# A change to a kernel

A Trainium2 kernel in Tile for eight cores. Each change is traced through the code before it is run; then its result is given, and at the end why.

## The inputs

From the reference program:

~~~python
kernel_name = 'mk_vit_tower_postln_d1_tok_img512_r4_b3beee'
~~~

The reference program's inputs, by name, type and shape, before any split over the cores:

~~~text
x: bfloat16 [128, 64, 64, 3]
L0_tok_conv_w: bfloat16 [16, 16, 15, 128]
L0_tok_conv_b: bfloat16 [128]
L0_tok_gamma: bfloat16 [128]
L0_tok_beta: bfloat16 [128]
L0_tok_dense_w: bfloat16 [128, 128]
L0_tok_dense_b: bfloat16 [128]
L0_attn_w_qkv: bfloat16 [384, 128]
L0_attn_w_o: bfloat16 [128, 128]
L0_ffn_Wr: bfloat16 [128, 4]
L0_ffn_br: bfloat16 [4]
L0_ffn_Wgate: bfloat16 [4, 128, 4]
L0_ffn_bgate: bfloat16 [4, 4]
L0_ffn_W1: bfloat16 [16, 128, 512]
L0_ffn_W3: bfloat16 [16, 128, 512]
L0_ffn_W2: bfloat16 [16, 512, 128]
~~~

## The kernel

This version passes the check below.

~~~python
from concourse import mybir
BF = mybir.dt.bfloat16
F16 = mybir.dt.float16
F32 = mybir.dt.float32
I32 = mybir.dt.int32
ALU = mybir.AluOpType
ACT = mybir.ActivationFunctionType
AX = mybir.AxisListType
def _tap(name, ap):
    pass
def input_shard_spec():
    return {"x": (("core_a", "core_b", "hbm"), None, None, None)}
def _compute(tc, ins, mine, sb, ps, done):
    nc = tc.nc
    V, S, G, T = nc.vector, nc.scalar, nc.gpsimd, nc.tensor
    def sbt(shape, dt, name):
        return sb.tile(shape, dt, name=name)
    x = ins["x"]
    cw4 = ins["L0_tok_conv_w"]
    cwh = cw4[:].rearrange("(h i) j s d -> h (i j) (s d)", h=2)
    X = sbt([128, 8 * 192], BF, "X")
    wt = sbt([128, 5, 2, 384], BF, "wt")
    wh = sbt([128, 2, 128], BF, "wh")
    Xr = sbt([128, 192], BF, "Xr")
    Xh = sbt([128, 4, 2, 64], BF, "Xh")
    warm = sbt([128, 128], BF, "warm")
    ident = sbt([128, 128], F32, "ident")
    tiny = sbt([128, 4], F32, "tiny")
    V.memset(ident[:], 1.0)
    V.memset(warm[:], 0.0)
    V.memset(wt[96:128, 3, 1, :], 0.0)
    V.memset(wt[0:32, 4, 0, :], 0.0)
    V.memset(wt[96:128, 1, :, :], 0.0)
    V.memset(wt[0:1, 2, :, :], 0.0)
    V.memset(wh[:], 0.0)
    V.memset(Xr[:], 0.0)
    V.memset(tiny[:], -0.5)
    nhalf = tiny[:, 0:1]
    V.memset(Xh[:], 0.0)
    V.memset(Xh[0:64, :, 0, 48:49], 1.0)
    def wide(n):
        return warm[:].unsqueeze(1).broadcast_to([128, n, 128])
    xh = x[:].rearrange("b (p h i) w c -> h (b p) (i w c)", p=4, h=2)
    xrow = x[:].rearrange("b i w c -> (b i) (w c)")
    def cslice(rows, cols):
        return cwh[:, rows, cols].rearrange("h p f -> p h f")
    nc.sync.dma_start(out=X[0:64, :], in_=xh[0])
    nc.scalar.dma_start(out=X[64:128, :], in_=xh[1])
    nc.sync.dma_start(out=wt[:, 0, :, :], in_=cslice(slice(0, 128), slice(0, 384)))
    nc.scalar.dma_start(out=wt[0:112, 3, :, :], in_=cslice(slice(16, 128), slice(1152, 1536)))
    nc.sync.dma_start(out=wt[16:128, 4, :, :], in_=cslice(slice(0, 112), slice(1536, 1920)))
    nc.scalar.dma_start(out=wt[0:112, 1, :, :], in_=cslice(slice(1, 113), slice(384, 768)))
    nc.sync.dma_start(out=wt[112:128, 3, 0, :], in_=cwh[1, 0:16, 1152:1536])
    nc.sync.dma_start(out=wt[0:16, 4, 1, :], in_=cwh[0, 112:128, 1536:1920])
    nc.sync.dma_start(out=wt[16:128, 2, :, :], in_=cslice(slice(15, 127), slice(768, 1152)))
    nc.sync.dma_start(out=wt[112:127, 1, :, :], in_=cslice(slice(113, 128), slice(384, 768)))
    nc.sync.dma_start(out=wt[1:16, 2, :, :], in_=cslice(slice(0, 15), slice(768, 1152)))
    qkvb = sbt([128, 3, 128], BF, "qkvb")
    nc.sync.dma_start(out=qkvb[:], in_=ins["L0_attn_w_qkv"][:].rearrange("(s o) i -> o s i", s=3))
    dwb = sbt([128, 128], BF, "dwb")
    nc.sync.dma_start(out=dwb[:], in_=ins["L0_tok_dense_w"][:])
    colb = sbt([128, 4], BF, "colb")
    for i, n in enumerate(("L0_tok_gamma", "L0_tok_beta", "L0_tok_dense_b")):
        nc.sync.dma_start(out=colb[:, i:i + 1], in_=ins[n][:].unsqueeze(1))
    wob = sbt([128, 128], BF, "wob")
    nc.sync.dma_start(out=wob[:], in_=ins["L0_attn_w_o"][:])
    wrb = sbt([128, 20], BF, "wrb")
    nc.sync.dma_start(out=wrb[:, 0:4], in_=ins["L0_ffn_Wr"][:])
    nc.sync.dma_start(out=wrb[:, 4:20].rearrange("d (g e) -> d g e", g=4), in_=ins["L0_ffn_Wgate"][:].rearrange("g d e -> d g e"))
    rbb = sbt([128, 20], BF, "rbb")
    nc.sync.dma_start(out=rbb[:, 0:4], in_=ins["L0_ffn_br"][:].unsqueeze(0).broadcast_to([128, 4]))
    nc.sync.dma_start(out=rbb[:, 4:20], in_=ins["L0_ffn_bgate"][:].rearrange("g e -> (g e)").unsqueeze(0).broadcast_to([128, 16]))
    w1 = sbt([128, 16, 512], BF, "w1")
    w3 = sbt([128, 16, 512], BF, "w3")
    w2 = sbt([128, 16, 512], BF, "w2")
    for q in range(4):
        e = slice(4 * q, 4 * q + 4)
        nc.sync.dma_start(out=w1[:, e, :], in_=ins["L0_ffn_W1"][e].rearrange("e p h -> p e h"))
        nc.sync.dma_start(out=w3[:, e, :], in_=ins["L0_ffn_W3"][e].rearrange("e p h -> p e h"))
        nc.sync.dma_start(out=w2[:, e, :], in_=ins["L0_ffn_W2"][e].rearrange("e (p k) d -> p e (k d)", k=4))
    S.activation(tiny[:, 1:2], tiny[:, 0:1], ACT.Exp)
    pi = sbt([128, 3], I32, "pi")
    G.iota(pi[:, 0:1], pattern=[[0, 1]], base=0, channel_multiplier=1)
    G.affine_select(out=ident[:], in_=ident[:], pattern=[[-1, 128]], compare_op=ALU.is_equal, fill=0.0, base=0, channel_multiplier=1)
    hm = sbt([128, 8, 16], F16, "hm")
    G.memset(hm[:], 1.0)
    G.affine_select(out=hm[:], in_=hm[:], pattern=[[-16, 8], [0, 16]], compare_op=ALU.is_ge, fill=0.0, base=0, channel_multiplier=1)
    G.affine_select(out=hm[:], in_=hm[:], pattern=[[16, 8], [0, 16]], compare_op=ALU.is_ge, fill=0.0, base=15, channel_multiplier=-1)
    nc.gpsimd.dma_start(out=Xr[1:64, :], in_=xrow[15:15 + 16 * 63:16, :])
    nc.gpsimd.dma_start(out=Xr[64:127, :], in_=xrow[16:16 + 16 * 63:16, :])
    for h in range(2):
        nc.gpsimd.dma_start(out=wh[64:112, h, :], in_=cw4[15 * h, :, 9 + 3 * h:12 + 3 * h, :])
    for h in range(2):
        nc.gpsimd.dma_start(out=wh[0:24, h, :], in_=cw4[h * 8:h * 8 + 8, 0, 3:6, :])
        nc.gpsimd.dma_start(out=wh[24:48, h, :], in_=cw4[h * 8:h * 8 + 8, 15, 6:9, :])
    nc.gpsimd.dma_start(out=wh[48:49, 0, :], in_=ins["L0_tok_conv_b"][:].unsqueeze(0))
    avg = sbt([128, 128], F32, "avg")
    G.memset(avg[:], 1.0 / 128)
    vx = sbt([128, 2, 2, 4, 96], F16, "vx")
    G.memset(vx[:], 0.0)
    hm32 = sbt([128, 8, 16], F32, "hm32")
    G.tensor_copy(hm32[:], hm[:])
    dq = sbt([128, 16], F32, "dq")
    def cols(ap):
        return ap.rearrange("p g (b r) -> p g b r", b=2)[:, :, :, 0:16]
    def win(ap, h):
        return ap[:, h // 2, 32 * (h % 2):32 * (h % 2) + 32]
    idb = sbt([128, 128], BF, "idb")
    V.tensor_copy(idb[:], ident[:])
    idh = sbt([128, 128], F16, "idh")
    pm = sbt([128, 4], F32, "pm")
    V.tensor_scalar(out=pi[:, 1:2], in0=pi[:, 0:1], scalar1=3, scalar2=None, op0=ALU.bitwise_and)
    V.tensor_scalar(out=pi[:, 2:3], in0=pi[:, 0:1], scalar1=15, scalar2=None, op0=ALU.bitwise_and)
    pf = sbt([128, 2], F32, "pf")
    V.tensor_copy(pf[:], pi[:, 1:3])
    V.tensor_scalar(out=pm[:, 0:1], in0=pf[:, 0:1], scalar1=0.5, scalar2=None, op0=ALU.is_gt)
    V.tensor_scalar(out=pm[:, 1:2], in0=pf[:, 0:1], scalar1=2.5, scalar2=None, op0=ALU.is_lt)
    V.tensor_scalar(out=pm[:, 2:3], in0=pf[:, 1:2], scalar1=14.5, scalar2=None, op0=ALU.is_lt)
    V.tensor_scalar(out=pm[:, 3:4], in0=pf[:, 1:2], scalar1=0.5, scalar2=None, op0=ALU.is_gt)
    wps = ps.tile([128, 512], F32, name="wps", tag="a")
    for _ in range(7):
        T.matmul(wps[:], warm[:], wide(4), start=True, stop=True)
    X4 = X[:].rearrange("p (i w c) -> p i w c", i=8, w=64)
    Xp = sbt([128, 4, 3, 128], BF, "Xp")
    for c in (0, 1, 2):
        dst = Xp[:, :, c, :].rearrange("p x (i j) -> p i x j", i=8)
        src = X4[:, :, :, c].rearrange("p i (x j) -> p i x j", x=4)
        (S.copy if c == 2 else V.tensor_copy)(dst, src)
    xT = sbt([128, 4, 2, 256], BF, "xT")
    def flip(c, bank, eng):
        xp = ps.tile([128, 4, 2, 64], BF, name="xp", tag=bank)
        for px in range(4):
            src = Xp[:, px, c, :] if c < 3 else Xh[:, px].rearrange("p a k -> p (a k)")
            T.transpose(xp[:, px].rearrange("k h b -> k (h b)"), src, idb[:])
        dst = xT[:, c].rearrange("k h (b x) -> k x h b", x=4)
        (V.tensor_copy if eng is V else S.copy)(dst, xp[:])
    flip(0, "e", V)
    flip(1, "f", S)
    flip(2, "g", V)
    V.tensor_copy(Xh[:, 1:4, 0, 0:24].rearrange("p x (i c) -> p x i c", c=3), X4[:, :, 15:63:16, :].rearrange("p i w c -> p w i c"))
    V.tensor_copy(Xh[:, 0:3, 0, 24:48].rearrange("p x (i c) -> p x i c", c=3), X4[:, :, 16:64:16, :].rearrange("p i w c -> p w i c"))
    for r in range(2):
        pr = slice(64 * r, 64 * r + 64)
        V.tensor_scalar(
            out=Xh[pr, :, 1, 0:48], in0=Xr[pr, :].rearrange("p (x k) -> p x k", x=4),
            scalar1=pm[pr, r:r + 1], scalar2=None, op0=ALU.mult)
    for s in (1, 2):
        V.tensor_scalar(out=wt[:, s], in0=wt[:, s], scalar1=pm[:, s + 1:s + 2], scalar2=None, op0=ALU.mult)
    V.tensor_copy(idh[:], ident[:])
    order = [(s, kt) for s in (0, 3, 4, 1, 2) for kt in range(6)]
    ys_ = [ps.tile([128, 128], F32, name="y", tag="ah"[t]) for t in range(2)]
    def conv():
        for n, (s, kt) in enumerate(order):
            if n % 6 == 0:
                for t in range(2):
                    for (s_, k_) in order[n:n + 6]:
                        T.matmul(ys_[t][:], xT[:, k_ // 2, k_ % 2, t * 128:t * 128 + 128], wt[:, s_, k_ % 2, (k_ // 2) * 128:(k_ // 2) * 128 + 128], start=(n == 0 and k_ == 0), stop=False)
                if n == 6:
                    flip(3, "e", S)
                    setup0()
        for t in range(2):
            for h in range(2):
                T.matmul(ys_[t][:], xT[:, 3, h, t * 128:t * 128 + 128], wh[:, h, :], start=False, stop=(h == 1))
    col = sbt([128, 4], F32, "col")
    dw = sbt([128, 128], F32, "dw")
    voT = sbt([128, 2, 128], F32, "voT")
    wqm = sbt([128, 8, 128], BF, "wqm")
    A = sbt([128, 8, 128], BF, "A")
    wr = sbt([128, 20], F32, "wr")
    rb = sbt([128, 20], F32, "rb")
    wrc = sbt([128, 20], F32, "wrc")
    big = sbt([128, 2, 128], F32, "big")
    hmf = sbt([128, 8], F32, "hmf")
    def setup0():
        V.tensor_copy(hmf[:], hm[:, :, 0])
        V.tensor_reduce(out=dq[:], in_=ident[:].rearrange("p (h q) -> p q h", h=8), axis=AX.X, op=ALU.add)
        for h in range(8):
            if h % 2:
                S.activation(wqm[:, h, :], qkvb[:, 0, :], ACT.Copy, scale=hmf[:, h:h + 1])
            else:
                V.tensor_scalar(out=wqm[:, h, :], in0=qkvb[:, 0, :], scalar1=hmf[:, h:h + 1], scalar2=None, op0=ALU.mult)
        S.copy(dw[:], dwb[:])
        S.copy(col[:, 0:3], colb[:, 0:3])
    def setup1():
        for g in range(2):
            ap_ = ps.tile([128, 4, 128], F32, name="ap_", tag="eg"[g])
            for h in range(4):
                T.matmul(ap_[:, h, :], wqm[:, 4 * g + h, :], qkvb[:, 1, :], start=True, stop=True)
            S.copy(A[:, 4 * g:4 * g + 4, :], ap_[:])
        wtp = ps.tile([128, 2, 128], BF, name="wtp", tag="e")
        T.transpose(wtp[:, 0, :], qkvb[:, 2, :], idb[:])
        T.transpose(wtp[:, 1, :], wob[:], idb[:])
        S.copy(voT[:], wtp[:])
    def wcopy():
        S.copy(wr[:], wrb[:])
        S.copy(rb[:], rbb[:])
    def wcent():
        wmp = ps.tile([128, 20], F32, name="wmp", tag="h")
        T.matmul(wmp[:], avg[:], wr[:], start=True, stop=True)
        V.tensor_tensor(out=wrc[:], in0=wr[:], in1=wmp[:], op=ALU.subtract)
    def preload():
        S.activation(tiny[:, 2:3], tiny[:, 0:1], ACT.Silu)
    def fill(n):
        idle = ps.tile([128, 256], F32, name="idle", tag="h" if "rr" in D[1] else "f")
        for _ in range(n):
            T.matmul(idle[:, 0:256], warm[:], wide(2), start=True, stop=True)
    def rstd(dst, mvt, eps):
        vv = sb.tile([128, 1], F32, name="vv", bufs=4)
        V.tensor_scalar(out=vv[:], in0=mvt[:, 1:2], scalar1=eps, scalar2=None, op0=ALU.add)
        G.tensor_tensor(out=dst, in0=vv[:], in1=nhalf, op=ALU.pow)
    h2h = sbt([128, 2, 128], F16, "h2h")
    h2T = sbt([128, 256], F16, "h2T")
    tw = sbt([128, 2, 16], F32, "tw")
    routed = set()
    begun = []
    banks = [dict(zip(
        ("y", "yp", "hp", "zp0", "zp1", "vp", "sc", "ptp", "rr", "rq", "cx", "lp", "h2p"), k))
        for k in ("acbdcbdcbacdc", "hghhgehgfegeg")]
    D = [{"y": ys_[t]} for t in range(2)]
    def w(t, name, shape, dt=F32):
        D[t][name] = sb.tile([128] + shape, dt, name=name, bufs=2)
        return D[t][name][:]
    def pw(t, name, shape, dt=F32):
        D[t][name] = ps.tile([128] + shape, dt, name=name, tag=banks[t][name])
        return D[t][name][:]
    def stats(t, src, k):
        V.bn_stats(out=w(t, "st" + k, [6]), in_=D[t][src][:])
    def aggr(t, k, eps):
        V.bn_aggr(out=w(t, "mv" + k, [2]), in_=D[t]["st" + k][:])
        rstd(w(t, "rs" + k, [1]), D[t]["mv" + k], eps)
    def norm1(t):
        d = D[t]
        mv, rs = d["mv1"], d["rs1"]
        yn = w(t, "yn", [128])
        if t == 0:
            V.tensor_scalar(out=yn, in0=d["y"][:], scalar1=mv[:, 0:1], scalar2=rs[:], op0=ALU.subtract, op1=ALU.mult)
        else:
            V.scalar_tensor_tensor(out=w(t, "nb", [1]), in0=mv[:, 0:1], scalar=-1.0, in1=rs[:], op0=ALU.mult, op1=ALU.mult)
            S.activation(yn, d["y"][:], ACT.Identity, scale=rs[:], bias=d["nb"][:])
        _tap("yn%d" % t, yn)
    def turn1(t):
        T.transpose(pw(t, "yp", [128]), D[t]["yn"][:], ident[:])
    def affine(t):
        yT, yp = w(t, "yT", [128]), D[t]["yp"][:]
        if t == 0:
            V.tensor_scalar(out=yT, in0=yp, scalar1=col[:, 0:1], scalar2=col[:, 1:2], op0=ALU.mult, op1=ALU.add)
        else:
            S.activation(yT, yp, ACT.Identity, scale=col[:, 0:1], bias=col[:, 1:2])
    def dense(t):
        T.matmul(pw(t, "hp", [128]), dw[:], D[t]["yT"][:], start=True, stop=True)
    def bias16(t):
        hTb, hp = w(t, "hTb", [128], BF), D[t]["hp"][:]
        if t == 0:
            V.tensor_scalar(out=hTb, in0=hp, scalar1=col[:, 2:3], scalar2=None, op0=ALU.add)
        else:
            S.activation(hTb, hp, ACT.Identity, bias=col[:, 2:3], scale=1.0)
    def bias32(t):
        S.activation(w(t, "hT", [128]), D[t]["hp"][:], ACT.Identity, bias=col[:, 2:3], scale=1.0)
        _tap("hT%d" % t, D[t]["hT"][:])
    def zmm(t, g):
        zp = pw(t, "zp%d" % g, [4, 8, 16])
        for h in range(4):
            T.matmul(zp[:, h].rearrange("p i q -> p (i q)"), A[:, 4 * g + h, :], D[t]["hTb"][:], start=True, stop=True)
    def zcopy(t, g):
        Zs = w(t, "Zs", [8, 8, 16], BF) if g == 0 else D[t]["Zs"][:]
        (V.tensor_copy if g else S.copy)(Zs[:, :, 4 * g:4 * g + 4, :].rearrange("p i h q -> p h i q"), D[t]["zp%d" % g][:])
    def scores(t):
        sc = pw(t, "sc", [8, 16])
        for i in range(8):
            T.matmul(sc[:, i, :], D[t]["Zs"][:, i].rearrange("p h q -> p (h q)"), D[t]["hTb"][:, i * 16:(i + 1) * 16], start=True, stop=True)
    def values(t):
        T.matmul(pw(t, "vp", [128]), D[t]["hT"][:], voT[:, 0, :], start=True, stop=True)
    def vsplit(t, k):
        vph = D[t]["vp"][:].rearrange("p (g b v) -> p g b v", g=4, b=2)
        if k == 0:
            S.copy(cols(vx[:, t, 0]), vph)
        else:
            V.tensor_tensor(out=cols(vx[:, t, 1]), in0=vph, in1=cols(vx[:, t, 0]), op=ALU.subtract)
    def rowmax(t):
        V.tensor_reduce(out=w(t, "mx", [8]), in_=D[t]["sc"][:], axis=AX.X, op=ALU.max)
    def submax(t):
        V.tensor_tensor(out=w(t, "sm_", [8, 16]), in0=D[t]["sc"][:], in1=D[t]["mx"][:].unsqueeze(2).broadcast_to([128, 8, 16]), op=ALU.subtract)
    def expo(t):
        S.activation(w(t, "pe", [8, 16], F16), D[t]["sm_"][:], ACT.Exp, scale=0.25)
    def turn2(t):
        T.transpose(pw(t, "ptp", [128], F16), D[t]["pe"][:].rearrange("p i k -> p (i k)"), idh[:])
    def ptcopy(t):
        S.copy(w(t, "pt", [8, 16], F16), D[t]["ptp"][:].rearrange("p (h q) -> p h q", h=8))
    def resid(t, k):
        if k == 0:
            T.matmul(pw(t, "rr", [128]), D[t]["hT"][:], ident[:], start=True, stop=False, skip_group_check=True)
        else:
            T.matmul(pw(t, "rq", [128]), ident[:], D[t]["hT"][:], start=True, stop=False, skip_group_check=True)
    def zsum(t):
        V.tensor_reduce(out=w(t, "z", [8]), in_=D[t]["pe"][:], axis=AX.X, op=ALU.add)
    def zinv(t):
        V.reciprocal(w(t, "rz", [8]), D[t]["z"][:])
        G.tensor_tensor(
            out=w(t, "Dz", [8, 16]), in0=D[t]["rz"][:].unsqueeze(2).broadcast_to([128, 8, 16]),
            in1=dq[:].unsqueeze(1).broadcast_to([128, 8, 16]), op=ALU.mult)
    def spread(t, g):
        PT = w(t, "PT", [8, 8, 16], F16) if g == 0 else D[t]["PT"][:]
        V.tensor_tensor(
            out=PT[:, 4 * g:4 * g + 4], in0=D[t]["pt"][:, 4 * g:4 * g + 4, :].unsqueeze(2).broadcast_to([128, 4, 8, 16]),
            in1=hm[:].unsqueeze(1).broadcast_to([128, 4, 8, 16]), op=ALU.mult)
    def mix(t, g):
        cx = pw(t, "cx", [2, 128]) if g == 0 else D[t]["cx"][:]
        for h in range(4 * g, 4 * g + 4):
            r = slice(32 * (h // 2), 32 * (h // 2) + 32)
            for k in range(2):
                T.matmul(cx[r, 0, :], win(vx[:, t, k], h), D[t]["PT"][:, h].rearrange("p i q -> p (i q)"), start=(h % 2 + k == 0), stop=(h % 2 + k == 2), skip_group_check=True, tile_position=(0, r.start))
    def zmat(t):
        T.matmul(D[t]["cx"][:, 1, :], hm32[:].rearrange("p h q -> p (h q)"), D[t]["Dz"][:].rearrange("p i q -> p (i q)"), start=True, stop=True, skip_group_check=True)
    def zcol(t):
        S.copy(w(t, "rzT", [128]), D[t]["cx"][:, 1, :])
    def ctx(t):
        V.tensor_tensor(out=w(t, "ct", [128]), in0=D[t]["cx"][:, 0, :], in1=D[t]["rzT"][:], op=ALU.mult)
    def outp(t, k):
        if k == 0:
            T.matmul(D[t]["rr"][:], D[t]["ct"][:], voT[:, 1, :], start=False, stop=True, skip_group_check=True)
        else:
            T.matmul(D[t]["rq"][:], voT[:, 1, :], D[t]["ct"][:], start=False, stop=True, skip_group_check=True)
    def rcopy(t):
        S.copy(w(t, "rT", [128]), D[t]["rq"][:])
    def logit(t):
        T.matmul(pw(t, "lp", [20]), D[t]["rT"][:], wrc[:], start=True, stop=True)
    def norm2(t):
        V.tensor_scalar(out=h2h[:, t, :], in0=D[t]["rr"][:], scalar1=D[t]["mv2"][:, 0:1], scalar2=D[t]["rs2"][:], op0=ALU.subtract, op1=ALU.mult)
    def turn3(t):
        T.transpose(pw(t, "h2p", [128], F16), h2h[:, t, :], idh[:])
        S.copy(h2T[:, t * 128:t * 128 + 128], D[t]["h2p"][:])
    def route(t):
        def n(name, shape=(5, 4)):
            return sb.tile([128] + list(shape), F32, name=name, bufs=2)
        def b4(ap):
            return ap.unsqueeze(2).broadcast_to([128, 5, 4])
        lg = n("lg")
        V.scalar_tensor_tensor(
            out=lg[:].rearrange("p g k -> p (g k)"), in0=D[t]["lp"][:], scalar=D[t]["rs2"][:], in1=rb[:], op0=ALU.mult, op1=ALU.add)
        _tap("lg%d" % t, lg[:].rearrange("p g k -> p (g k)"))
        yield
        m1 = n("m1", (5,))
        V.tensor_reduce(out=m1[:], in_=lg[:], axis=AX.X, op=ALU.max)
        yield
        Ls = n("Ls")
        V.tensor_tensor(out=Ls[:], in0=lg[:], in1=b4(m1[:]), op=ALU.subtract)
        th = n("th")
        S.activation(th[:], Ls[:], ACT.Tanh, scale=0.5)
        yield
        i1 = n("i1")
        V.tensor_scalar(out=i1[:], in0=Ls[:], scalar1=0.0, scalar2=None, op0=ALU.is_ge)
        yield
        dn = n("dn")
        V.tensor_scalar(out=dn[:], in0=th[:], scalar1=-1.0, scalar2=1.0, op0=ALU.mult, op1=ALU.add)
        yield
        rdn = n("rdn")
        V.reciprocal(rdn[:], dn[:])
        yield
        ee = n("ee")
        V.scalar_tensor_tensor(out=ee[:], in0=th[:], scalar=1.0, in1=rdn[:], op0=ALU.add, op1=ALU.mult)
        yield
        e2 = n("e2")
        V.scalar_tensor_tensor(out=e2[:], in0=i1[:], scalar=-2.0, in1=ee[:], op0=ALU.mult, op1=ALU.add)
        sm = n("sm", (5,))
        V.tensor_reduce(out=sm[:], in_=ee[:], axis=AX.X, op=ALU.add)
        yield
        m2 = n("m2", (5,))
        V.tensor_reduce(out=m2[:], in_=e2[:], axis=AX.X, op=ALU.max)
        u = n("u", (5,))
        V.tensor_scalar(out=u[:], in0=sm[:], scalar1=0.9, scalar2=-1.0, op0=ALU.mult, op1=ALU.add)
        q1 = n("q1", (5,))
        V.tensor_scalar(out=q1[:], in0=sm[:], scalar1=1e-9, scalar2=1.0, op0=ALU.mult, op1=ALU.add)
        yield
        ac = n("ac", (5,))
        V.tensor_tensor(out=ac[:], in0=u[:], in1=m2[:], op=ALU.is_ge)
        i2 = n("i2")
        V.tensor_tensor(out=i2[:], in0=e2[:], in1=b4(m2[:]), op=ALU.is_equal)
        yield
        m2a = n("m2a", (5,))
        V.tensor_tensor(out=m2a[:], in0=ac[:], in1=m2[:], op=ALU.mult)
        yield
        den = n("den", (5,))
        V.tensor_tensor(out=den[:], in0=m2a[:], in1=q1[:], op=ALU.add)
        a2 = n("a2")
        V.tensor_tensor(out=a2[:], in0=i2[:], in1=b4(m2a[:]), op=ALU.mult)
        yield
        rd = n("rd", (5,))
        V.reciprocal(rd[:], den[:])
        a12 = n("a12")
        V.tensor_tensor(out=a12[:], in0=a2[:], in1=i1[:], op=ALU.add)
        yield
        aw = n("aw")
        V.tensor_tensor(out=aw[:], in0=a12[:], in1=b4(rd[:]), op=ALU.mult)
        yield
        V.scalar_tensor_tensor(
            out=tw[:, t, :].rearrange("p (g k) -> p g k", k=4), in0=aw[:, 1:5, :], scalar=0.5,
            in1=aw[:, 0, :].unsqueeze(2).broadcast_to([128, 4, 4]), op0=ALU.mult, op1=ALU.mult)
        routed.add(t)
        _tap("tw%d" % t, tw[:, t, :])
    def paced(gen, gap):
        for _ in gen:
            yield gap
    def ffn(base):
        h1, h3, sg, gg, yp, yo = {}, {}, {}, {}, {}, {}
        late, ready = [], []
        def up1(n):
            t, e = divmod(n, 16)
            h1[n] = ps.tile([128, 4, 128], F32, name="h1", tag="ab"[n % 2])
            for k in range(4):
                T.matmul(h1[n][:, k, :], w1[:, e, k::4], h2T[:, t * 128:t * 128 + 128], start=True, stop=True)
        def silu(n):
            sg[n] = sb.tile([128, 4, 128], BF, name="sg", bufs=4)
            S.activation(sg[n][:], h1[n][:], ACT.Silu)
        def up3(n):
            t, e = divmod(n, 16)
            h3[n] = ps.tile([128, 4, 128], F32, name="h3", tag="cd"[n % 2])
            for k in range(4):
                T.matmul(h3[n][:, k, :], w3[:, e, k::4], h2T[:, t * 128:t * 128 + 128], start=True, stop=True)
        def gate(n):
            gg[n] = sb.tile([128, 4, 128], BF, name="gg", bufs=4)
            V.tensor_tensor(out=gg[n][:], in0=h3[n][:], in1=sg[n][:], op=ALU.mult)
        def down(n):
            e = n % 16
            yp[n] = ps.tile([128, 128], F32, name="yp2", tag="ef"[n % 2])
            for k in range(4):
                T.matmul(yp[n][:], gg[n][:, k, :], w2[:, e, k * 128:(k + 1) * 128], start=(k == 0), stop=(k == 3))
        def scale(n):
            t, e = divmod(n, 16)
            if e > 12:
                return
            yo[n] = sb.tile([128, 128], F16, name="yo", bufs=8)
            if t in routed:
                S.activation(yo[n][:], yp[n][:], ACT.Copy, scale=tw[:, t, e:e + 1])
            else:
                S.copy(yo[n][:], yp[n][:])
                late.append(n)
        def add(n):
            ready.append(n)
            while ready and ready[0] // 16 in routed:
                k = ready.pop(0)
                t, e = divmod(k, 16)
                if e > 12:
                    V.scalar_tensor_tensor(out=big[:, t, :], in0=yp[k][:], scalar=tw[:, t, e:e + 1], in1=big[:, t, :], op0=ALU.mult, op1=ALU.add)
                    if e == 15:
                        start(last(t), 0.25)
                    continue
                if k in late:
                    G.tensor_tensor(out=yo[k][:], in0=yo[k][:], in1=tw[:, t, e:e + 1].to_broadcast([128, 128]), op=ALU.mult)
                G.tensor_tensor(out=big[:, t, :], in0=h2h[:, t, :] if e == 0 else big[:, t, :], in1=yo[k][:], op=ALU.add)
        for n in range(32):
            for delay, step in ((0.0, up1), (0.45, silu), (0.85, up3), (1.3, gate), (2.45, down), (2.9, scale), (3.3, add)):
                at(base + 0.8 * n + delay, step, n)
    def last(t):
        st = sb.tile([128, 6], F32, name="st3", bufs=2)
        mv3 = sb.tile([128, 2], F32, name="mv3", bufs=2)
        rs3 = sb.tile([128, 1], F32, name="rs3", bufs=2)
        V.bn_stats(out=st[:], in_=big[:, t, :])
        yield 0.3
        V.bn_aggr(out=mv3[:], in_=st[:])
        yield 0.2
        rstd(rs3[:], mv3, 1e-5)
        yield 1.0
        V.tensor_scalar(out=mine[t][:], in0=big[:, t, :], scalar1=mv3[:, 0:1], scalar2=rs3[:], op0=ALU.subtract, op1=ALU.mult)
        done(t)
        yield 0.1
    queue = []
    def start(gen, delay):
        queue.append([now[0] + delay, len(queue), gen])
    def at(time, fn, *args):
        def once():
            fn(*args)
            yield 0.0
        queue.append([time, len(queue), once()])
    now = [0.0]
    def run(*steps):
        for fn, *args in steps:
            fn(*args)
    conv()
    run((stats, 0, "y", "1"), (setup1,), (aggr, 0, "1", 1e-3), (stats, 1, "y", "1"), (aggr, 1, "1", 1e-3), (fill, 3),
        (norm1, 0), (norm1, 1), (turn1, 0), (affine, 0), (fill, 1), (turn1, 1), (affine, 1), (wcopy,),
        (dense, 0), (bias16, 0), (dense, 1), (bias16, 1),
        (zmm, 0, 0), (zmm, 0, 1), (zcopy, 0, 0), (zcopy, 0, 1), (bias32, 0), (bias32, 1), (zmm, 1, 0), (zmm, 1, 1), (zcopy, 1, 0), (zcopy, 1, 1),
        (scores, 0), (rowmax, 0), (values, 0), (vsplit, 0, 0), (submax, 0), (expo, 0), (vsplit, 0, 1),
        (scores, 1), (rowmax, 1), (values, 1), (turn2, 0), (ptcopy, 0), (submax, 1), (expo, 1), (vsplit, 1, 0),
        (zsum, 0), (zinv, 0), (resid, 0, 0), (spread, 0, 0), (turn2, 1), (ptcopy, 1), (spread, 0, 1), (vsplit, 1, 1),
        (resid, 0, 1), (resid, 1, 0), (resid, 1, 1), (zsum, 1), (zinv, 1), (spread, 1, 0),
        (mix, 0, 0), (mix, 0, 1), (zmat, 0), (zcol, 0), (spread, 1, 1), (ctx, 0), (mix, 1, 0), (mix, 1, 1), (zmat, 1), (zcol, 1),
        (outp, 0, 0), (stats, 0, "rr", "2"), (outp, 0, 1), (rcopy, 0), (ctx, 1), (outp, 1, 0), (outp, 1, 1), (aggr, 0, "2", 1e-5), (wcent,),
        (stats, 1, "rr", "2"), (aggr, 1, "2", 1e-5), (rcopy, 1), (preload,), (fill, 4), (logit, 0), (fill, 1),
        (norm2, 0), (logit, 1), (turn3, 0))
    ffn(0.1)
    start(paced(route(0), 0.2), 0.0)
    start(paced(route(1), 0.2), 0.1)
    at(0.5, norm2, 1)
    at(2.0, turn3, 1)
    while queue:
        item = min(queue, key=lambda q: (q[0], q[1]))
        now[0] = item[0]
        try:
            item[0] += next(item[2])
        except StopIteration:
            queue.remove(item)
def kernel(tc, ins, outs):
    nc = tc.nc
    o = outs[0][:].rearrange("(r t b) k f -> t (b k) r f", r=8, t=2)
    with tc.sbuf_pool(name="sbuf", bufs=1) as sb, tc.psum_pool(name="psum", bufs=1) as ps:
        mine = [sb.tile([128, 128], BF, name="mine%d" % t) for t in range(2)]
        every = [sb.tile([128, 8, 128], BF, name="every%d" % t) for t in range(2)]
        def done(t):
            with tc.collective(replica_groups=[list(range(8))], shared_outs=[every[t][:]], sems=1) as cc:
                (recv,) = cc.sems
                cc.remote_dma_broadcast_einops(every[t][:], mine[t][:], remote_sem=recv, repeat="R p f -> S p R f")
                cc.wait_inc(recv, 16, acquire=[every[t][:]])
            nc.sync.dma_start(out=o[t], in_=every[t][:])
        with tc.manual_schedule(engines={mybir.EngineType.PE, mybir.EngineType.Activation, mybir.EngineType.DVE}):
            _compute(tc, ins, mine, sb, ps, done)
~~~

## The check

Each version is built for the chip and then run in the instruction-level simulator with its race detector on. The run must end, and the outputs must be finite and agree with the reference within bounds. A version can fail by a data race, a semaphore race, a deadlock, NaN or inf, wrong values, a read of memory that it has not written, or a refusal by the build. The simulator fills memory that was never written with NaN and refuses most reads of bytes that still belong to an earlier tile. Tile gives a tile its slot at its first write; tiles of one tag take their slots in the order in which the code first writes them, while other ready work may be reordered; a deadlock over slots is found when the kernel is built.

## Change 1, to the kernel above

~~~diff
--- before.py
+++ after.py
@@ -475,6 +475,7 @@
     def run(*steps):
         for fn, *args in steps:
             fn(*args)
+    routes = [route(t) for t in range(2)]
     conv()
     run((stats, 0, "y", "1"), (setup1,), (aggr, 0, "1", 1e-3), (stats, 1, "y", "1"), (aggr, 1, "1", 1e-3), (fill, 3),
         (norm1, 0), (norm1, 1), (turn1, 0), (affine, 0), (fill, 1), (turn1, 1), (affine, 1), (wcopy,),
@@ -487,10 +488,10 @@
         (mix, 0, 0), (mix, 0, 1), (zmat, 0), (zcol, 0), (spread, 1, 1), (ctx, 0), (mix, 1, 0), (mix, 1, 1), (zmat, 1), (zcol, 1),
         (outp, 0, 0), (stats, 0, "rr", "2"), (outp, 0, 1), (rcopy, 0), (ctx, 1), (outp, 1, 0), (outp, 1, 1), (aggr, 0, "2", 1e-5), (wcent,),
         (stats, 1, "rr", "2"), (aggr, 1, "2", 1e-5), (rcopy, 1), (preload,), (fill, 4), (logit, 0), (fill, 1),
-        (norm2, 0), (logit, 1), (turn3, 0))
+        (norm2, 0), (logit, 1), (next, routes[0]), (turn3, 0), (next, routes[1]))
     ffn(0.1)
-    start(paced(route(0), 0.2), 0.0)
-    start(paced(route(1), 0.2), 0.1)
+    start(paced(routes[0], 0.15), 0.0)
+    start(paced(routes[1], 0.8), 4.0)
     at(0.5, norm2, 1)
     at(2.0, turn3, 1)
     while queue:
~~~

### Trace

1. The diff, in order.
 - Hunk 1 adds `routes = [route(t) for t in range(2)]` before `conv()`, creating two generator objects.
 - Hunk 2a inserts `(next, routes[0])` before `(turn3, 0)` and `(next, routes[1])` after it. It touches `lg`, `lp` (tag d for t=0, tag e for t=1), `rs2`, `rb`.
 - Hunk 2b paces the rest: route 0 every 0.15 from 0.0, route 1 every 0.8 from 4.0. It touches the time of `tw` and `routed`, hence the branches in `scale` and `add`.

2. Does creating the generators early emit or look up anything? `route` contains `yield`, so its body starts only at the first `next`. `def route(t)`, `tw`, `routed` and `D` all stand above hunk 1. `run` calls `fn(*args)`, that is `next(routes[0])`, and the generator stops at the `yield` after `lg`. Nothing is emitted early.

3. What does the moved `lg` read? Its operands are `D[t]["lp"]`, `D[t]["rs2"]`, `rb`.
 - t=0: `(logit, 0)` and `(aggr, 0, "2", 1e-5)` precede it; `rb` comes from `(wcopy,)`.
 - t=1: `(aggr, 1, "2", 1e-5)` and `(logit, 1)` both precede `(next, routes[1])`.
 
 Each name has its writer earlier in the code. The instruction is the same VectorE one as before, with a single PSUM tensor input and an SBUF scalar.

4. Which PSUM slots follow? From `banks`, `lp` is in d for t=0 and e for t=1.
 - The next tile in d is `h3[1]`, first written by `up3(1)` at 0.1+0.8+0.85=1.75.
 - The next in e is `yp[0]`, first written by `down(0)` at 2.55.
 
 Both reads of `lp` now come before `ffn` emits anything, so each slot is released sooner in program order. For `lp1`, the previous holder of e is `rq`, read by `(rcopy, 1)` before `logit`. `h2p` for t=0 is in c, whose previous holder `cx` was last read by `(ctx, 0)`; the moved step does not touch c.

5. Are the route tiles safe under the slower pacing? `n(...)` gives every name `bufs=2`, and each name is made once per t, so two tiles fill two slots with no reuse. Stretching route 1 therefore keeps no later tile waiting. For `lg` and the others, route 0 writes first and route 1 second.

6. When is `tw` ready? Counting yields: lg, m1, Ls/th, i1, dn, rdn, ee, e2/sm, m2/u/q1, ac/i2, m2a, den/a2, rd/a12, aw make 14, then the `tw` segment. With lg consumed, the `tw` segment is the 14th remaining call, after 13 gaps.
 - Route 0: 13×0.15=1.95. First user `scale(0)` is at 0.1+2.9=3.0.
 - Route 1: 4.0+13×0.8=14.4. First user `scale(16)` is at 0.1+12.8+2.9=15.8.
 
 Margins are 1.05 and 1.4, so `t in routed` holds at both and `late` stays empty.

7. Could an `add` be held back? `add(0)` is at 3.4, `add(16)` at 16.2 and `add(31)` at 0.1+24.8+3.3=28.2. Each finds its t in `routed`, so `ready` empties every time. For e>12, `add(13)` at 13.8 reads `yp[13]` in tag f; the next f tile, `yp[15]`, begins at 14.55. `add(29)` at 26.6 likewise precedes `down(31)` at 27.35. `last(0)` starts from `add(15)` at 15.4, as its code dictates.

8. Can route 1, spread among the experts, make a cycle on the ordered queues? VectorE gets m1 at 4.0 and `Ls` at 4.8; ScalarE gets `th` right after `Ls`; `dn` comes at 6.4. Each instruction is emitted after all its producers, and the gates and silus between do not depend on route 1. Emission order is itself a feasible order, and Tile generates the semaphores for `Ls`→`th`→`dn`. A Tanh between Silus may cost a table load, which the Trainium skill's ScalarE page describes as inserted by the compiler back end before an activation that needs one. That is time only.

9. Does the arithmetic change? No operand or constant in `route` changed, and `norm2(1)` at 0.5 and `turn3(1)` at 2.0 keep their places. `h2T` for t=1 is first needed by `up1(16)` at 12.9.

10. Weighing: no fault emerged. The riskiest new access is `scale(16)` reading `tw[:, 1, 0:1]` after the much slower route 1. It is closed by `start(paced(routes[1], 0.8), 4.0)`, which finishes at 14.4 before 15.8, with `if t in routed` guarding it besides. The forecast is a pass.

Verdict before the run: it passes the check (chance of passing: 94 in 100).

### Result

The version passed the check.

## Why change 1 passed

A near version deadlocked:

~~~text
concourse.bass_interp.DeadlockException: Deadlock detected!
Tile yp2_673 (needed by I-674, InstMatmult from kernel.py::426) is waiting for a slot of tag 'e' of pool 'psum' (bufs=1); all of that tag's slots are held by lp_584.
If the tiles on a line above must be live at the same time, raise bufs= for their tag or give some of them another tag.
Core 0, ins I-675, InstMatmult from kernel.py::426 deadlocked waiting for instruction I-674, InstMatmult from kernel.py::426 to start in instruction I-675
Core 0, ins I-676, InstMatmult from kernel.py::426 deadlocked waiting for instruction I-675, InstMatmult from kernel.py::426 to start in instruction I-676
[cut]
~~~

From that version to this one:

~~~diff
--- before.py
+++ after.py
@@ -476,4 +476,5 @@
         for fn, *args in steps:
             fn(*args)
+    routes = [route(t) for t in range(2)]
     conv()
     run((stats, 0, "y", "1"), (setup1,), (aggr, 0, "1", 1e-3), (stats, 1, "y", "1"), (aggr, 1, "1", 1e-3), (fill, 3),
@@ -488,8 +489,8 @@
         (outp, 0, 0), (stats, 0, "rr", "2"), (outp, 0, 1), (rcopy, 0), (ctx, 1), (outp, 1, 0), (outp, 1, 1), (aggr, 0, "2", 1e-5), (wcent,),
         (stats, 1, "rr", "2"), (aggr, 1, "2", 1e-5), (rcopy, 1), (preload,), (fill, 4), (logit, 0), (fill, 1),
-        (norm2, 0), (logit, 1), (turn3, 0))
+        (norm2, 0), (logit, 1), (next, routes[0]), (turn3, 0), (next, routes[1]))
     ffn(0.1)
-    start(paced(route(0), 0.2), 0.0)
-    start(paced(route(1), 0.8), 4.0)
+    start(paced(routes[0], 0.15), 0.0)
+    start(paced(routes[1], 0.8), 4.0)
     at(0.5, norm2, 1)
     at(2.0, turn3, 1)
~~~

The weakest place is tag `e`, with one slot. For t=1 `lp` sits in `e`, and `down(0)` at 0.1+2.45=2.55 first-writes the next tile there, `yp2`. The slot is free only once `lg`, the sole reader of `lp`, has run.

In the near version `lg` is the first step of `start(paced(route(1), 0.8), 4.0)`, so VectorE gets it at 4.0. `gate(3)`, at 0.1+2.4+1.3=3.8, stands ahead of it and needs `up3(3)`, at 3.35, which TensorE holds behind `down(0)`. The order of both engines is fixed by `tc.manual_schedule`. So `down(0)` waits for `lg`, `lg` for `gate(3)`, and `gate(3)` for `down(0)`. The message names this slot: `yp2_673` waits for tag `e`, "held by lp_584".

Here `(next, routes[1])` emits that `lg` before `ffn(0.1)` queues anything, so the slow remainder from 4.0 begins at `m1` and reads no PSUM. In the kernel before the change, `start(paced(route(1), 0.2), 0.1)` put `lg` at 0.1, also ahead of 2.55.

The message gives the single slot of tag `e` and its holder, `lp_584`. That Tile frees a slot only after every access of its tile is Tile's own rule, which the message does not state. The order that satisfies it comes from the code.

On a chip. No chip run of this version is shown, and a pass in the simulator leaves that open.

The trace in hindsight. The forecast was right. Step 4 decided it: it put `lp` of t=1 in `e`, found `yp[0]` as the next tile there at 2.55, and placed both reads before `ffn`. Step 10 named the read of `tw` as the riskiest access; the near version's run shows that the hold on `e` was the edge. The recounted times stand: 13 gaps give 1.95 and 14.4, against users at 3.0 and 15.8. The pass settles step 8's question whether the slow remainder of route 1 can make a cycle among the experts. No step rested on left-out lines.

To carry over. When a paced generator's start is moved later among steps on manually ordered engines, find the PSUM tile its first step reads and check that this read is emitted before the next first write under the same tag, and before any step that depends on that write.
